# A change to a kernel

A Trainium2 kernel in raw Bass. Each change is traced through the code before it is run; then its result is given, and at the end why.

## The inputs

From the reference program:

~~~python
kernel_name = 'mk_flamingo_gated_d1_seqx_r4_e28f19'
~~~

The reference program's inputs, by name, type and shape:

~~~text
x: float32 [4, 512, 512]
itok_BxS_13_99985: int32 [4, 512]
ctx_2048: float32 [4, 512, 512]
g_xattn: float32 [1]
g_ffn: float32 [1]
L0_ffn_gate_w: float32 [512, 1536]
L0_ffn_up_w: float32 [512, 1536]
L0_ffn_down_w: float32 [1536, 512]
L0_ffn_gate_scale: float32 [1536]
L0_ffn_up_scale: float32 [1536]
L0_ffn_down_scale: float32 [512]
~~~

## The kernel

This version passes the check below. Parts that the changes do not touch are left out, as marked.

~~~python
from contextlib import ExitStack
import concourse.bass as bass
from concourse import mybir
F32, F16, BF16, I32 = mybir.dt.float32, mybir.dt.float16, mybir.dt.bfloat16, mybir.dt.int32
ALU = mybir.AluOpType
ACT = mybir.ActivationFunctionType
AX = mybir.AxisListType
RMAX = bass.bass_isa.ReduceOp.max
ds = bass.ds
P = 128
LN_EPS = 1e-5
VOCAB, EXPERTS = 25000, 4
PER_EXPERT = VOCAB // EXPERTS
X_SCALE = 2.0 ** 11
POW2_MASK = 0x7F800000
FP8_STEP = 2.0 ** 20
FP8_FLOOR = FP8_STEP * 2.0 ** -6 * (1 + 2.0 ** -19)
def build(nc, x, token_ids, ctx, g_xattn, g_ffn, gate_w, up_w, down_w, gate_scale, up_scale, down_scale, out):
    B, S, D = x.shape
    TOK = B * S
    TILES = TOK // P
    E = ctx.shape[0]
    KC = D // P
    INNER = gate_w.shape[1]
    IC = INNER // P
    STEPS = TILES + E - 1
    GROUPS = TOK // 512
    TPG = TILES // GROUPS
    SLABS = 3 * IC
    EARLY = 22
    EARLY_NORMS = 18
    MORE_GU = 26
    LAST_DOWN = 32
# ... lines 34 to 36 left out
    ROUNDS = TILES + STATS1_LEAD + STATS2_LAG
    assert E == EXPERTS and KC == 4 and D == 512 and IC == 3 * KC
    x_rows = x.rearrange("b s d -> (b s) d")
    out_rows = out.rearrange("b s d -> (b s) d")
# ... lines 41 to 45 left out
    with ExitStack() as stack:
        def sb(name, shape, dt):
            return stack.enter_context(nc.sbuf_tensor(name, shape, dt))
        def sem(name):
            return stack.enter_context(nc.semaphore(name))
# ... lines 51 to 124 left out
        us_rows = sb("us_rows", [IC, P], F32)
        gs = sb("gs", [P, IC], F32)
        us = sb("us", [P, IC], F32)
        dsc = sb("dsc", [P, D], F32)
        dsb = sb("dsb", [P, D], F32)
# ... lines 130 to 154 left out
        f_inv = sb("f_inv", [P, IC], F32)
        gate_mul = sb("gate_mul", [P, IC], F32)
        up_mul0 = sb("up_mul0", [P, IC], F32)
        up_mul = sb("up_mul", [P, IC], F32)
        bank = [stack.enter_context(nc.psum_tensor(f"bank{i}", [P, 512], F32)) for i in range(8)]
        Z, HT, XT, Y, X2T, SMALL = bank[0], bank[1], bank[2], bank[3], bank[4], bank[6]
        MT_SECOND = [bank[4], bank[3], bank[5], bank[7]]
        MT_NEXT = [bank[5], bank[7], bank[4]]
        MT_FIRST = [bank[5], bank[7], bank[0], bank[1]]
        ACC = [bank[0], bank[1], bank[2], bank[3]]
        GATE = [bank[5], bank[7]]
        UP = [bank[6], bank[4]]
        M_SUM = 192
# ... lines 168 to 185 left out
        scales_T = sem("scales_T")
        scales_done = sem("scales_done")
        tanh_done = sem("tanh_done")
        gates_done = sem("gates_done")
        ssq_done = sem("ssq_done")
        msum_done = sem("msum_done")
# ... lines 192 to 225 left out
        norm_done = sem("norm_done")
        fchain = sem("fchain")
        norms_read = sem("norms_read")
        b2_done = sem("b2_done")
        pool_f = sem("pool_f")
        binv_done = sem("binv_done")
        fscale_done = sem("fscale_done")
        gate_done = sem("gate_done")
        up_done = sem("up_done")
        sg_done = sem("sg_done")
        fuse_done = sem("fuse_done")
# ... lines 237 to 244 left out
        N_CONSTS = 14
        def slab_tile(g, t):
            v = X2[:, g, :, :, :, :] if isinstance(g, int) else X2[:, ds(g, 1), :, :, :, :]
            pat = "p a k t i -> p (a k t i)" if isinstance(g, int) else "p g a k t i -> p (g a k t i)"
            return v.rearrange(pat).bitcast(F32)[:, t * D:(t + 1) * D]
        def x2_part(tile, part):
            if isinstance(tile, int):
                return X2[:, tile // TPG, part, :, tile % TPG, :]
            return X2[:, ds(tile >> 2, 1), part, :, ds(tile & 3, 1), :].rearrange("p a k b i -> p (a k b) i")
        def x2_group(g, part, k):
            if isinstance(g, int):
                return X2[:, g, part, k, :, :].rearrange("p t i -> p (t i)")
            return X2[:, ds(g, 1), part, k, :, :].rearrange("p g t i -> p (g t i)")
        def slab_slot(n):
            return n % 2 if first_slab(6) <= n < EARLY else n % 4
        def slab_turn(n):
            return sum(slab_slot(m) == slab_slot(n) for m in range(n + 1))
        def slab_before(n):
            return max((m for m in range(n) if slab_slot(m) == slab_slot(n)), default=None)
        def gu_slab(a, k):
            return 2 * KC * a + k if 2 * KC * a + k < EARLY_NORMS else MORE_GU + k - 2
        def down_slab(c):
            return EARLY_NORMS + c if c < 2 * KC else LAST_DOWN + c - 2 * KC
        def experts(s, lo, code):
            if lo % 2 == 0:
                return code & 3, (code >> 2) & 3
            return (s - ((code >> 4) & 15)) & 3, code & 3
        def quantised(lo):
            return 0 if lo < 3 or lo >= STEPS else 1 if 6 <= lo < 12 or 14 <= lo < 18 else 2
        def first_slab(lo):
            return sum(quantised(i) for i in range(lo))
        def slot_of(n, lo, i):
            return slab_slot(n) if isinstance(n, int) else (first_slab(lo) + i) % 2
        def slabs_of(s, lo):
            return [s - lo + first_slab(lo) + i for i in range(quantised(lo))]
        def squared_of(s, lo):
            n = 2 if lo in (4, 5) else quantised(lo) if 6 <= lo < STEPS - 1 else 0
            return [s - lo + max(first_slab(lo) - 2, 0) + i for i in range(n)]
        def is_last_unit(g, c):
            return isinstance(g, int) and g == GROUPS - 1 and c == IC - 1
        def fuse_part(g, c, part):
            return last_parts[:, part, :] if is_last_unit(g, c) else (fh, fl)[part][:, c % 2, :]
        def xs_tile(tile):
            if isinstance(tile, int):
                return xs[:, tile, :]
            return xs[:, ds(tile, 1), :].rearrange("p a d -> p (a d)")
        def ln_col(r, which, i):
            if isinstance(r, int):
                return ln_tab[:, r, which, i:i + 1]
            return ln_tab[:, ds(r, 1), which, i:i + 1].rearrange("p a i -> p (a i)")
        block = stack.enter_context(nc.Block())
        @block.sync
        def _(sp):
# ... lines 298 to 305 left out
            def load_slab(n):
                if slab_before(n) is not None:
                    sp.wait_ge(sum_done, slab_before(n) + 1)
                for a in range(3):
                    for k in range(2 * KC):
                        if n == gu_slab(a, k):
                            src = (gate_v if k < KC else up_v)[:, k % KC, a * 512:(a + 1) * 512]
                for c in range(IC):
                    if n == down_slab(c):
                        src = down_v[:, c, :]
                sp.dma_start(ws[:, slab_slot(n)], src).then_inc(w_in[slab_slot(n)], 16)
# ... lines 317 to 323 left out
        def _(pool):
# ... lines 325 to 350 left out
            def gather(t, done):
                g.indirect_dma_start(out=xs[:, t, :], out_offset=None, in_=x_rows[:],
                                     in_offset=bass.IndirectOffsetOnAxis(ap=order[:, t:t + 1], axis=0)
                                     ).then_inc(done, 16)
            def ln_scalars(r, slot, lo, hi):
                rr = slice(r, r + 1) if isinstance(r, int) else ds(r, 1)
                pool.wait_ge(mv_done, r + 1)
                g.tensor_tensor(ln_tab[:, rr, lo:hi, 0], prep[:, slot:slot + 1, lo:hi, 1], ln_half[:, :, lo:hi],
                                ALU.pow).then_inc(ln_chain, 1)
                pool.wait_ge(ln_chain, r + 1)
                g.tensor_tensor(ln_tab[:, rr, lo:hi, 1], prep[:, slot:slot + 1, lo:hi, 0], ln_tab[:, rr, lo:hi, 0],
                                ALU.mult).then_inc(ln_done, 1)
            def step_scalars(s, tile):
                g.tensor_tensor(step_ln[:, ds(s, 1), :], ln_tab[:, ds(tile, 1), 0, :],
                                mask[:, ds(s, 1)].unsqueeze(2).to_broadcast([P, 1, 2]),
                                ALU.mult).then_inc(step_ln_done, 1)
            def next_scalars(s):
                code = g.value_load(walk[0:1, ds(s, 1)], min_val=0, max_val=4095)
                step_scalars(s + 1, (code >> 4) & 15)
# ... lines 370 to 392 left out
            def round_slab(n, slot):
                pool.wait_ge(big_done, n + 1)
                if not (isinstance(n, int) and n == 0):
                    pool.wait_ge(q_done, n)
                g.tensor_tensor(w_sum[:], ws[:, slot], w_big[:, slot], ALU.add).then_inc(sum_done, 1)
                pool.wait_ge(sum_done, n + 1)
                dst = W8[:, n, :] if isinstance(n, int) else W8[:, ds(n, 1), :].rearrange("p a n -> p (a n)")
                g.tensor_tensor(dst, w_sum[:], w_big[:, slot], ALU.subtract).then_inc(q_done, 1)
            def ffn_norm(i, lo, hi):
                pool.wait_ge(b2_done, i + 1)
                g.tensor_tensor(b_inv[:, lo:hi], b2c[:, lo:hi], mhalf[:, lo:hi], ALU.pow).then_inc(pool_f, 1)
                pool.wait_ge(pool_f, i + 1)
                g.tensor_scalar(f_top[:, lo:hi], b_inv[:, lo:hi], 2.0 ** 15 / 512, None,
                                ALU.mult).then_inc(binv_done, 1)
            def step(s, lo):
                if 1 <= lo < STEPS - 3:
                    pool.wait_ge(ln_done, s + 4)
                    next_scalars(s + 2)
                ln_scalars(s + STATS1_LEAD, lo % 2, 0 if lo + STATS1_LEAD < TILES else 1,
                           2 if lo >= STATS2_LAG else 1)
                slabs = slabs_of(s, lo)
                for i, n in enumerate(slabs):
                    if lo < STEPS - 1 or i == 0:
                        round_slab(n, slot_of(n, lo, i))
# ... lines 417 to 431 left out
            for t in range(TILES):
# ... lines 433 to 439 left out
                g.indirect_dma_start(out=out_rows[:], out_offset=bass.IndirectOffsetOnAxis(
                    ap=order[:, t:t + 1], axis=0), in_=xs[:, t, :], in_offset=None).then_inc(stored, 16)
            pool.wait_ge(stored, 16 * TILES)
        @block.scalar
        def _(act):
            a = nc.scalar
            def squares(e):
                act.wait_ge(ctx_in[e % 2], 16 * (e // 2 + 1))
                if e:
                    act.wait_ge(ssq_done, e)
                a.activation(junk[:], cs[:, e % 2].rearrange("p r d -> p (r d)"), ACT.Square,
                             accum_out=part_ssq[:, e:e + 1]).then_inc(ssq_done, 1)
            def expert_high(e, chunks, banks):
                act.wait_ge(mscale_done, e + 1)
                for k in chunks:
                    act.wait_ge(mT_done, KC * e + k + 1)
                    a.activation(Mh[:, (e * KC + k) * 512:(e * KC + k + 1) * 512], banks[k % len(banks)][:],
                                 ACT.Identity, scale=m_scale[:, e:e + 1]).then_inc(mhi_done, 1)
            def normalise(s, tile):
                act.wait_ge(step_ln_done, s + 1)
                if isinstance(s, int):
                    mul, add = step_ln[:, s, 0:1], step_ln[:, s, 1:2]
                else:
                    mul, add = (step_ln[:, ds(s, 1), i:i + 1].rearrange("p a i -> p (a i)") for i in range(2))
                a.activation(xn[:], xs_tile(tile), ACT.Identity, scale=mul, bias=add).then_inc(xn_done, 1)
            def x_high(s):
                act.wait_ge(xT_done, s + 1)
                a.activation(xTh[:], XT[:], ACT.Copy, scale=X_SCALE).then_inc(xhi_done, 1)
            def normalise2(tile):
                act.wait_ge(ln_done, tile + STATS2_LAG + STATS1_LEAD + 1)
                if not (isinstance(tile, int) and tile == 0):
                    act.wait_ge(x2T_done, tile)
                r = tile + STATS1_LEAD + STATS2_LAG
                a.activation(x2n[:], xs_tile(tile), ACT.Identity, scale=ln_col(r, 1, 0),
                             bias=ln_col(r, 1, 1)).then_inc(x2n_done, 1)
            def x2_high(tile, src):
                act.wait_ge(x2T_done, tile + 1)
                a.activation(x2_part(tile, 0), src[:].rearrange("p (k i) -> p k i", k=KC),
                             ACT.Copy, scale=X_SCALE).then_inc(x2hi_done, 1)
            def slab_abs(n, slot, count, before):
                act.wait_ge(w_in[slot], 16 * count)
                if before is not None:
                    act.wait_ge(q_done, before + 1)
                a.activation(w_big[:, slot], ws[:, slot], ACT.Abs, scale=FP8_STEP).then_inc(abs_done, 1)
            def slab_square(n, slot, count):
                act.wait_ge(q_done, n + 1)
                if not (isinstance(count, int) and count < 2):
                    act.wait_ge(norm_done, count - 1)
                w = W8[:, n, :] if isinstance(n, int) else W8[:, ds(n, 1), :].rearrange("p a n -> p (a n)")
                a.activation(sq[:, slot, :], w, ACT.Square).then_inc(sq_done, 1)
            def scale_down(c):
                act.wait_ge(fscale_done, 1 + c // (2 * KC))
                act.wait_ge(q_done, down_slab(c) + 1)
                w = W8[:, down_slab(c), :]
                a.activation(w, w, ACT.Copy, scale=f_inv[:, c:c + 1]).then_inc(scaled, 1)
# ... lines 495 to 500 left out
            a.activation(tgx[:], gx[:], ACT.Tanh).then_inc(tanh_done, 1)
            a.activation(tgf[:], gf[:], ACT.Tanh).then_inc(tanh_done, 1)
            normalise(0, 0)
            expert_high(1, range(2), MT_SECOND)
            x_high(0)
            expert_high(1, range(2, KC), MT_SECOND)
            squares(2)
            act.wait_ge(walk_done, 1)
            def step(s, lo):
                prev, nxt = lo >= 1, lo < STEPS - 1
                code = a.value_load(walk[0:1, ds(s, 1)], min_val=0, max_val=4095)
                e = code & 3
                if prev:
                    act.wait_ge(hT_done, s)
                    if lo >= 2:
                        act.wait_ge(y_done, s - 1)
                    a.activation(hTh[:], HT[:], ACT.Copy).then_inc(hhi_done, 1)
                if nxt:
                    act.wait_ge(xT_done, s + 1)
                    if lo >= 2:
                        act.wait_ge(x1_done, s - 1)
                    if lo == 0:
                        act.wait_ge(gathered[1], 32)
                    normalise(s + 1, (code >> 4) & 15)
                for i, n in enumerate(slabs_of(s, lo)):
                    slot = slot_of(n, lo, i)
                    if isinstance(n, int):
                        slab_abs(n, slot, slab_turn(n), slab_before(n))
                    else:
                        slab_abs(n, slot, (n - slot) >> 1, n - 2)
                if 1 <= lo < E - 1:
                    expert_high(lo + 1, range(KC - 1), MT_NEXT)
                act.wait_ge(z_done, s + 1)
                if prev:
                    act.wait_ge(h_done, s)
                a.activation(silu_z[:], Z[:], ACT.Silu, scale=z_scale[:, ds(e, 1)]).then_inc(silu_done, 1)
                if nxt:
                    x_high(s + 1)
                if 1 <= lo < E - 1:
                    expert_high(lo + 1, [KC - 1], MT_NEXT)
                if lo >= X2_LAG:
                    x2_high(s - X2_LAG, X2T)
                for i, n in enumerate(squared_of(s, lo)):
                    slab_square(n, (max(first_slab(lo) - 2, 0) + i) % 2, n)
                if lo + 1 >= X2_LAG:
                    normalise2(s + 1 - X2_LAG)
                if lo == 0:
                    squares(3)
            for s in range(6):
                step(s, s)
            with act.Fori(3, 6) as half:
                step(2 * half, 6)
                step(2 * half + 1, 7)
            step(12, 12)
            step(13, 13)
            with act.Fori(7, 9) as half:
                step(2 * half, 14)
                step(2 * half + 1, 15)
            step(STEPS - 1, STEPS - 1)
            def last_h_high():
                act.wait_ge(hT_done, STEPS)
                act.wait_ge(y_done, STEPS - 1)
                a.activation(hTh[:], HT[:], ACT.Copy).then_inc(hhi_done, 1)
            def gate_silu(g, c):
                act.wait_ge(gate_done, g * IC + c + 1)
                if isinstance(g, int) and g == 0 and c % (2 * KC) == 0:
                    act.wait_ge(fscale_done, 1 + c // (2 * KC))
                if not (isinstance(g, int) and g * IC + c < 2):
                    act.wait_ge(fuse_done, g * IC + c - 1)
                a.activation(sg[:, c % 2, :], GATE[c % 2][:], ACT.Silu,
                             scale=gate_mul[:, c:c + 1]).then_inc(sg_done, 1)
            def fuse_high(g, c):
                act.wait_ge(fuse_done, g * IC + c + 1)
                if not (isinstance(g, int) and g * IC + c < 2 or is_last_unit(g, c)):
                    act.wait_ge(down_done, g * IC + c - 1)
                a.activation(fuse_part(g, c, 0), fuse[:, c % 2, :], ACT.Copy).then_inc(fh_done, 1)
            def late_abs(c):
                for n in range(EARLY + 2 * c, min(EARLY + 2 * c + 2, SLABS)):
                    slab_abs(n, slab_slot(n), slab_turn(n), slab_before(n))
            def late_second(c):
                for i in range(2):
                    if 4 <= c < 7:
                        n = MORE_GU + 2 * (c - 4) + i
                        slab_square(n, i, EARLY_NORMS + n - MORE_GU)
                    if 2 <= c < 4:
                        scale_down(KC + 2 * (c - 2) + i)
                    if 7 <= c < 9:
                        scale_down(2 * KC + 2 * (c - 7) + i)
            last_h_high()
            late_abs(0)
            x2_high(TILES - 3, XT)
            gate_silu(0, 0)
            normalise2(TILES - 2)
            scale_down(0)
            fuse_high(0, 0)
            x2_high(TILES - 2, XT)
            normalise2(TILES - 1)
            scale_down(1)
            gate_silu(0, 1)
            x2_high(TILES - 1, XT)
            fuse_high(0, 1)
            late_abs(1)
            scale_down(2)
            scale_down(3)
            def group(g, first, last):
                for c in range(2, IC):
                    gate_silu(g, c)
                    if first:
                        late_abs(c)
                    fuse_high(g, c)
                    if first:
                        late_second(c)
                if not last:
                    for c in range(2):
                        gate_silu(g + 1, c)
                        fuse_high(g + 1, c)
            group(0, True, False)
            with act.Fori(1, GROUPS - 1) as gi:
                group(gi, False, False)
            group(GROUPS - 1, False, True)
        @block.vector
        def _(dve):
            v = nc.vector
            chained = [0]
            def link(ins, s_, count):
                count[0] += 1
                ins.then_inc(s_, 1)
                dve.wait_ge(s_, count[0])
            mcount = [0]
            def expert_scale(e, between=None):
                c = slice(e, e + 1)
                dve.wait_ge(msum_done, e + 1)
                src = X2T[:, 0:1] if e == 0 else SMALL[:, M_SUM + e:M_SUM + e + 1]
                link(v.tensor_scalar(m_sum[:, c], src, 2.0 ** -40, 2.0 ** 80,
                                     ALU.max, ALU.min), mchain, mcount)
                link(v.tensor_scalar(half_exp[:, c], m_sum[:, c].bitcast(I32), 24, None,
                                     ALU.arith_shift_right), mchain, mcount)
                link(v.tensor_scalar(m_exp[:, c], half_exp[:, c], -1.0, float(127 + 77), ALU.mult, ALU.add),
                     mchain, mcount)
                if between is not None:
                    between()
                link(v.tensor_scalar(m_scale[:, c].bitcast(I32), m_exp[:, c], 23, None,
                                     ALU.logical_shift_left), mchain, mcount)
                link(v.reciprocal(m_inv[:, c], m_scale[:, c]), mchain, mcount)
                v.tensor_scalar(z_scale[:, c], m_inv[:, c], 1.0 / X_SCALE, None, ALU.mult)
                v.tensor_scalar(h_scale[:, c], m_scale[:, c], 2.0 ** -24 / X_SCALE, None, ALU.mult)
                v.tensor_tensor(m_inv2[:, c], m_inv[:, c], m_inv[:, c], ALU.mult).then_inc(mscale_done, 1)
            def expert_y_scale(e):
                c = slice(e, e + 1)
                dve.wait_ge(mscale_done, e + 1)
                v.scalar_tensor_tensor(out=y_scale[:, c], in0=m_inv2[:, c], scalar=tgx24[:, 0:1], in1=m_inv[:, c],
                                       op0=ALU.mult, op1=ALU.mult)
            def prepare(slot, lo, hi):
                v.tensor_scalar(prep[:, slot, lo:hi, 0], mv[:, slot, lo:hi, 0], -1.0, None, ALU.mult)
                v.tensor_scalar(prep[:, slot, lo:hi, 1], mv[:, slot, lo:hi, 1], LN_EPS, None,
                                ALU.add).then_inc(mv_done, 1)
            dve.wait_ge(ids_in, 16)
            dve.wait_ge(consts, N_CONSTS)
            for j in range(1, E):
                ins = v.tensor_scalar(cge[:, j], ids[:], float((E - j) * PER_EXPERT), None, ALU.is_ge)
            link(ins, sort_v, chained)
            v.tensor_tensor(onehot[:], cge[:, 1:E + 1, :].rearrange("p e c -> p (e c)"),
                            cge[:, 0:E, :].rearrange("p e c -> p (e c)"), ALU.subtract).then_inc(onehot_done, 1)
            dve.wait_ge(counts_done, 1)
            total = SMALL[:, 64:128]
            link(v.tensor_tensor_scan(incl[:], ones64[:], total, 0.0, ALU.mult, ALU.add), sort_v, chained)
            link(v.tensor_tensor(base[:], incl[:], total, ALU.subtract), sort_v, chained)
            v.tensor_tensor(rank_e[:], SMALL[:, 0:64], base[:], ALU.add).then_inc(rank_read, 1)
            dve.wait_ge(rank_read, 1)
            link(v.tensor_tensor(rank_m[:], rank_e[:], onehot[:], ALU.mult), sort_v, chained)
            link(v.tensor_reduce(rank_f[:], rank_m[:].rearrange("p (e c) -> p c e", e=E), AX.X, ALU.add),
                 sort_v, chained)
            link(v.tensor_copy(rank_i[:], rank_f[:]), sort_v, chained)
            v.tensor_scalar(tile_i[:], rank_i[:], 7, None, ALU.arith_shift_right)
            link(v.tensor_scalar(row_i[:], rank_i[:], P - 1, None, ALU.bitwise_and), sort_v, chained)
            v.tensor_copy(row_f[:], row_i[:])
            v.tensor_copy(tile_f[:], tile_i[:]).then_inc(place_done, 1)
# ... lines 678 to 686 left out
            def copy_order():
                dve.wait_ge(order_mm, 1)
                v.tensor_copy(order[:], SMALL[:, 128:128 + TILES]).then_inc(order_done, 1)
            expert_scale(0, copy_order)
            starts = [base[:, e * TILES:e * TILES + 1] for e in range(1, E)]
            for e in range(1, E):
                ins = v.tensor_scalar(bound[:, e - 1:e], starts[e - 1], float(TOK - 1), float(P * e - P),
                                      ALU.min, ALU.add)
            link(ins, sort_v, chained)
            link(v.tensor_scalar(past[:], step128[:], bound[:, 0:1], None, ALU.is_gt), sort_v, chained)
            link(v.scalar_tensor_tensor(out=past2[:], in0=step128[:], scalar=bound[:, 1:2], in1=past[:],
                                        op0=ALU.is_gt, op1=ALU.add), sort_v, chained)
            link(v.scalar_tensor_tensor(out=e_of[:], in0=step128[:], scalar=bound[:, 2:3], in1=past2[:],
                                        op0=ALU.is_gt, op1=ALU.add), sort_v, chained)
            v.scalar_tensor_tensor(out=pos[:], in0=e_of[:], scalar=-float(P), in1=step_pos[:],
                                   op0=ALU.mult, op1=ALU.add).then_inc(sort_v, 1)
            chained[0] += 1
            dve.wait_ge(sort_v, chained[0])
            v.tensor_scalar(cnt[:], pos[:], starts[0], None, ALU.is_ge).then_inc(sort_v, 1)
            chained[0] += 1
            v.tensor_copy(walk_f[:], e_of[:])
            link(v.scalar_tensor_tensor(out=tile_of[:], in0=step128[:], scalar=1.0 / P, in1=e_of[:],
                                        op0=ALU.mult, op1=ALU.subtract), sort_v, chained)
            link(v.scalar_tensor_tensor(out=walk_f[:, 1:], in0=e_of[:, :-1], scalar=4.0, in1=walk_f[:, 1:],
                                        op0=ALU.mult, op1=ALU.add), sort_v, chained)
            link(v.scalar_tensor_tensor(out=walk_f[:, :-1], in0=tile_of[:, 1:], scalar=16.0, in1=walk_f[:, :-1],
                                        op0=ALU.mult, op1=ALU.add), sort_v, chained)
            link(v.scalar_tensor_tensor(out=walk_f[:, 1:], in0=tile_of[:, :-1], scalar=256.0, in1=walk_f[:, 1:],
                                        op0=ALU.mult, op1=ALU.add), sort_v, chained)
            v.tensor_scalar(last_f[:], tile_of[:, STEPS - 1:STEPS], 64.0, e_of[:, STEPS - 1:STEPS], ALU.mult, ALU.add)
            link(v.tensor_copy(walk[:], walk_f[:]), sort_v, chained)
            v.tensor_scalar(walk_last[:], last_f[:], 4.0, None, ALU.mult).then_inc(walk_done, 1)
            dve.wait_ge(gathered[0], 16)
            v.bn_stats(stats[:, 0, 0, :], xs[:, 0, :]).then_inc(stats_done, 1)
# ... lines 721 to 734 left out
            def expert_low(e, chunks, banks):
                dve.wait_ge(mscale_done, e + 1)
                for k in chunks:
                    w = slice((e * KC + k) * 512, (e * KC + k + 1) * 512)
                    dve.wait_ge(mhi_done, KC * e + k + 1)
                    v.scalar_tensor_tensor(out=Ml[:, w], in0=banks[k % len(banks)][:], scalar=m_scale[:, e:e + 1],
                                           in1=Mh[:, w], op0=ALU.mult, op1=ALU.subtract).then_inc(mlo_done, 1)
            def slab_big(n, slot):
                dve.wait_ge(abs_done, n + 1)
                v.tensor_scalar(w_big[:, slot], w_big[:, slot], FP8_FLOOR, None, ALU.max).then_inc(big_done, 1)
            def tile_stats(slot, which, tile):
                return v.bn_stats(stats[:, slot, which, :], xs_tile(tile))
            def aggregate(r, slot, lo, hi):
                dve.wait_ge(stats_done, r + 1)
                if not (isinstance(r, int) and r < STATS1_LEAD):
                    dve.wait_ge(ln_done, r - 1)
                dve.nop(nofuse=True)
                for i in range(lo, hi):
                    ins = v.bn_aggr(mv[:, slot, i, :], stats[:, slot, i, :])
                ins.then_inc(aggregated, 1)
                dve.wait_ge(aggregated, r + 1)
                dve.nop(nofuse=True)
                prepare(slot, lo, hi)
            def x_low(dst, src, high, ready, n):
                dve.wait_ge(ready, n)
                return v.scalar_tensor_tensor(out=dst, in0=src, scalar=X_SCALE, in1=high, op0=ALU.mult,
                                              op1=ALU.subtract)
            def x2_low(tile, src):
                return x_low(x2_part(tile, 1), src[:].rearrange("p (k i) -> p k i", k=KC), x2_part(tile, 0),
                             x2hi_done, tile + 1)
            def h_low(s, lo):
                dve.wait_ge(hhi_done, s + 1)
                if lo >= 1:
                    dve.wait_ge(y_done, s)
                v.tensor_tensor(hTl[:], HT[:], hTh[:], ALU.subtract).then_inc(hlo_done, 1)
            expert_scale(1)
            expert_low(0, range(KC), MT_FIRST)
            dve.wait_ge(scales_T, 1)
            v.tensor_copy(gs[:], SMALL[:, 160:160 + IC])
            v.tensor_copy(us[:], SMALL[:, 176:176 + IC]).then_inc(scales_done, 1)
            dve.wait_ge(gathered[1], 32)
            tile_stats(1, 0, 1).then_inc(stats_done, 1)
            aggregate(1, 1, 0, 1)
            x_low(xTl[:], XT[:], xTh[:], xhi_done, 1).then_inc(xlo_done, 1)
            def add_expert(s, e, tile, xn_reads):
                dve.wait_ge(y_done, s + 1)
                if xn_reads is not None:
                    dve.wait_ge(xn_done, xn_reads)
                row = xs_tile(tile)
                v.scalar_tensor_tensor(out=row, in0=Y[:], scalar=y_scale[:, ds(e, 1)], in1=row,
                                       op0=ALU.mult, op1=ALU.add).then_inc(x1_done, 1)
            fcount, nread = [0], [0]
            def ffn_norms(norms, a0, a1):
                if a0 == 0:
                    dve.wait_ge(scales_done, 1)
                    dve.wait_ge(norm_done, EARLY_NORMS)
                    v.tensor_copy(late_norms[:, 0:2 * KC], SMALL[:, 4 * KC * KC:4 * KC * KC + 2 * KC])
                for a in range(a0, a1):
                    src = norms[:, (a - a0) * 2 * KC * KC:(a - a0 + 1) * 2 * KC * KC]
                    ins = v.tensor_reduce(col_ssq[:, :, a * KC:(a + 1) * KC],
                                          src.rearrange("p (w k j) -> p w j k", w=2, k=KC), AX.X, ALU.add)
                link(ins, norms_read, nread)
                c = slice(a0 * KC, a1 * KC)
                v.tensor_tensor(nn[:, c], col_ssq[:, 0, c], col_ssq[:, 1, c], ALU.mult)
                link(v.tensor_tensor(gu[:, c], gs[:, c], us[:, c], ALU.mult), fchain, fcount)
                link(v.tensor_tensor(gu2[:, c], gu[:, c], gu[:, c], ALU.mult), fchain, fcount)
                link(v.tensor_tensor(b2[:, c], nn[:, c], gu2[:, c], ALU.mult), fchain, fcount)
                v.tensor_scalar(b2c[:, c], b2[:, c], 1e-30, 1e38, ALU.max, ALU.min).then_inc(b2_done, 1)
            def ffn_scales(i, a0, a1):
                c = slice(a0 * KC, a1 * KC)
                dve.wait_ge(binv_done, i + 1)
                link(v.tensor_scalar(f_scale[:, c].bitcast(I32), f_top[:, c].bitcast(I32), POW2_MASK, None,
                                     ALU.bitwise_and), fchain, fcount)
                v.tensor_scalar(gate_mul[:, c], gs[:, c], 1.0 / X_SCALE, None, ALU.mult)
                link(v.tensor_scalar(up_mul0[:, c], us[:, c], 1.0 / X_SCALE, None, ALU.mult), fchain, fcount)
                v.tensor_tensor(up_mul[:, c], up_mul0[:, c], f_scale[:, c], ALU.mult)
                v.reciprocal(f_inv[:, c], f_scale[:, c]).then_inc(fscale_done, 1)
            def round_stats(s, lo):
                if lo == 0:
                    dve.wait_ge(gathered[3], 48)
                if lo == 3:
                    dve.wait_ge(gathered[4], 48)
                if lo == 6:
                    dve.wait_ge(gathered[5], 96)
                first, last = (0 if lo + STATS1_LEAD < TILES else 1), (2 if lo >= STATS2_LAG else 1)
                slot = lo % 2
                if first == 0:
                    ins = tile_stats(slot, 0, s + STATS1_LEAD)
                if last == 2:
                    dve.wait_ge(x1_done, s - 1)
                    ins = tile_stats(slot, 1, s - STATS2_LAG)
                ins.then_inc(stats_done, 1)
                aggregate(s + STATS1_LEAD, slot, first, last)
            def product_h(s, lo, e):
                dve.wait_ge(silu_done, s + 1)
                if lo >= 1:
                    dve.wait_ge(hT_done, s)
                v.scalar_tensor_tensor(out=h[:], in0=Z[:], scalar=h_scale[:, ds(e, 1)], in1=silu_z[:],
                                       op0=ALU.mult, op1=ALU.mult).then_inc(h_done, 1)
            def first_step(code):
                expert_low(1, range(KC), MT_SECOND)
                tile_stats(2, 0, 2).then_inc(stats_done, 1)
                aggregate(2, 2, 0, 1)
                product_h(0, 0, code & 3)
                x_low(xTl[:], XT[:], xTh[:], xhi_done, 2).then_inc(xlo_done, 1)
                h_low(0, 0)
                expert_scale(2)
                dve.wait_ge(gathered[2], 16)
                tile_stats(3, 0, 3).then_inc(stats_done, 1)
                aggregate(3, 3, 0, 1)
                dve.wait_ge(tanh_done, 2)
                v.tensor_scalar(tgx24[:], tgx[:], 2.0 ** 24, None, ALU.mult).then_inc(gates_done, 1)
                dve.wait_ge(gates_done, 1)
                expert_y_scale(0)
                expert_y_scale(1)
            def step(s, lo, code):
                if lo == 0:
                    return first_step(code)
                prev, nxt = lo >= 1, lo < STEPS - 1
                e, e_prev = experts(s, lo, code)
                tile_prev = (code >> 8) & 15 if lo % 2 == 0 else (s - 1 - e_prev) & 15
                if lo >= 2:
                    h_low(s - 1, lo - 1)
                if lo in (2, 3):
                    round_stats(2 * lo - 4, 2 * lo - 4)
                if lo >= 3:
                    round_stats(s, lo)
                for i, n in enumerate(slabs_of(s, lo)):
                    slab_big(n, slot_of(n, lo, i))
                if lo + 1 < E:
                    expert_y_scale(lo + 1)
                    expert_low(lo + 1, range(KC - 1), MT_NEXT)
                product_h(s, lo, e)
                if nxt:
                    x_low(xTl[:], XT[:], xTh[:], xhi_done, s + 2).then_inc(xlo_done, 1)
                if lo + 1 < E:
                    expert_low(lo + 1, [KC - 1], MT_NEXT)
                if lo >= X2_LAG:
                    x2_low(s - X2_LAG, X2T).then_inc(x2lo_done, 1)
                if lo == STEPS - 1:
                    ffn_norms(SMALL, 0, 2)
                if prev:
                    add_expert(s - 1, e_prev, tile_prev, s + 2 if nxt else None)
                if lo + 2 < E:
                    expert_scale(lo + 2)
                if lo == 2:
                    round_stats(1, 1)
                if lo == 4:
                    v.tensor_scalar(dsb[:], dsc[:], tgf[:, 0:1], None, ALU.mult).then_inc(gates_done, 1)
            def two_steps(half, lo):
                code = v.value_load(walk[0:1, ds(2 * half, 1)], min_val=0, max_val=4095)
                step(2 * half, lo, code)
                if lo < STEPS - 1:
                    step(2 * half + 1, lo + 1, code)
            for half in range(3):
                two_steps(half, 2 * half)
            with dve.Fori(3, 6) as half:
                two_steps(half, 6)
            two_steps(6, 12)
            with dve.Fori(7, 9) as half:
                two_steps(half, 14)
            two_steps(STEPS // 2, STEPS - 1)
            last = v.value_load(walk_last[0:1, 0:1], min_val=0, max_val=4095)
            h_low(STEPS - 1, STEPS - 1)
            dve.wait_ge(x1_done, STEPS - 1)
            tile_stats(1, 1, TILES - 2).then_inc(stats_done, 1)
            aggregate(STEPS + STATS1_LEAD, 1, 1, 2)
            ffn_scales(0, 0, 2)
            def late_slabs(c):
                for n in range(EARLY + 2 * c, min(EARLY + 2 * c + 2, SLABS)):
                    slab_big(n, slab_slot(n))
            def late_norm(c):
                dve.wait_ge(norm_done, EARLY_NORMS + 2 * (c - 4))
                v.tensor_copy(late_norms[:, 2 * KC * (c - 4):2 * KC * (c - 3)],
                              GATE[(c + 1) % 2][:, 0:2 * KC]).then_inc(norm_read, 1)
            def unit_fuse(g, c):
                u = g * IC + c
                dve.wait_ge(up_done, u + 1)
                dve.wait_ge(sg_done, u + 1)
                if not (isinstance(g, int) and g * IC + c < 2):
                    dve.wait_ge(fl_done, u - 1)
                v.scalar_tensor_tensor(out=fuse[:, c % 2, :], in0=UP[c % 2][:], scalar=up_mul[:, c:c + 1],
                                       in1=sg[:, c % 2, :], op0=ALU.mult, op1=ALU.mult).then_inc(fuse_done, 1)
            def unit_low(g, c):
                u = g * IC + c
                if not (isinstance(g, int) and g * IC + c < 2 or is_last_unit(g, c)):
                    dve.wait_ge(down_done, u - 1)
                dve.wait_ge(fh_done, u + 1)
                v.tensor_tensor(fuse_part(g, c, 1), fuse[:, c % 2, :], fuse_part(g, c, 0),
                                ALU.subtract).then_inc(fl_done, 1)
            x2_low(TILES - 3, XT).then_inc(x2lo_done, 1)
            late_slabs(0)
            unit_fuse(0, 0)
            add_expert(STEPS - 1, (last >> 2) & 3, (last >> 8) & 15, None)
            dve.wait_ge(x1_done, STEPS)
            tile_stats(0, 1, TILES - 1).then_inc(stats_done, 1)
            aggregate(STEPS + STATS1_LEAD + 1, 0, 1, 2)
            unit_low(0, 0)
            x2_low(TILES - 2, XT).then_inc(x2lo_done, 1)
            unit_fuse(0, 1)
            x2_low(TILES - 1, XT).then_inc(acc_free, TPG)
            unit_low(0, 1)
            late_slabs(1)
            def group(g, first, last):
                for c in range(2, IC):
                    unit_fuse(g, c)
                    if first and 5 <= c < 8:
                        late_norm(c)
                    unit_low(g, c)
                    if first:
                        late_slabs(c)
                    if first and c == 7:
                        dve.wait_ge(norm_read, 3)
                        ffn_norms(late_norms, 2, 3)
                        ffn_scales(1, 2, 3)
                if not last:
                    unit_fuse(g + 1, 0)
                    unit_low(g + 1, 0)
                for t in range(TPG):
                    if t < TPG - 1 or last:
                        dve.wait_ge(acc_done, g * (TPG - 1) + t + 1)
                    else:
                        dve.wait_ge(down_done, g * IC + IC)
                    v.tensor_tensor(slab_tile(g, t), ACC[t][:], dsb[:], ALU.mult).then_inc(acc_free, 1)
                    if last:
                        dve.wait_ge(acc_free, TPG + g * TPG + t + 1)
                        v.tensor_tensor(xs[:, g * TPG + t, :], xs[:, g * TPG + t, :], slab_tile(g, t),
                                        ALU.add).then_inc(added_last, 1)
                if not last:
                    unit_fuse(g + 1, 1)
                    unit_low(g + 1, 1)
            group(0, True, False)
            with dve.Fori(1, GROUPS - 1) as gi:
                group(gi, False, False)
            group(GROUPS - 1, False, True)
        @block.tensor
        def _(pe):
            t_ = nc.tensor
            def transpose4(dst, src, done):
                for k in range(KC):
                    ins = t_.matmul(dst[:, k * P:(k + 1) * P], src[:, k * P:(k + 1) * P], ident[:],
                                    is_transpose=True, start=(k == 0), stop=(k == KC - 1))
                ins.then_inc(done, 1)
            pe.wait_ge(consts, N_CONSTS)
            pe.wait_ge(onehot_done, 1)
            t_.matmul(SMALL[:, 0:64], below[:], onehot[:], start=True, stop=True)
            t_.matmul(SMALL[:, 64:128], ones[:], onehot[:], start=True, stop=True).then_inc(counts_done, 1)
            def expert_turn(e, chunks, banks):
                pe.wait_ge(ctx_in[e % 2], 16 * (e // 2 + 1))
                for k in chunks:
                    if e == 1 and k == 0:
                        pe.wait_ge(mscale_done, 1)
                    if e == 1 and k >= 2:
                        pe.wait_ge(mlo_done, k - 1)
                    if e >= 2 and k == 0:
                        pe.wait_ge(mlo_done, KC * e)
                    if e >= 2 and k == KC - 1:
                        pe.wait_ge(mlo_done, KC * e + 1)
                    for r in range(KC):
# ... lines 994 to 996 left out
            def expert_sum(e):
                pe.wait_ge(ssq_done, e + 1)
                if e == 1:
                    pe.wait_ge(order_done, 1)
                if e == 2:
                    pe.wait_ge(scales_done, 1)
                if e >= 1:
                    pe.wait_ge(mscale_done, e)
                dst = X2T[:, 0:1] if e == 0 else SMALL[:, M_SUM + e:M_SUM + e + 1]
                t_.matmul(dst, ones32[:], part_ssq[:, e:e + 1], start=True,
                          stop=True).then_inc(msum_done, 1)
# ... lines 1008 to 1028 left out
            def product(dst, e, high, low, done):
                n = 0
                for k in range(KC):
                    mh = Mh[:, ds(e * (KC * 512) + k * 512, 512)]
                    ml = Ml[:, ds(e * (KC * 512) + k * 512, 512)]
                    for lhs, rhs in ((high, mh), (high, ml), (low, mh)):
                        ins = t_.matmul(dst[:], lhs[:, k * P:(k + 1) * P], rhs, start=(n == 0), stop=(n == 3 * KC - 1))
                        n += 1
                ins.then_inc(done, 1)
            def turn_h(s):
                pe.wait_ge(h_done, s + 1)
                transpose4(HT, h, hT_done)
            def turn_x2(tile, dst):
                pe.wait_ge(x2n_done, tile + 1)
                if not (isinstance(tile, int) and tile == 0):
                    pe.wait_ge(x2lo_done, tile)
                transpose4(dst, x2n, x2T_done)
            def product_y(s, e):
                pe.wait_ge(hlo_done, s + 1)
                if not (isinstance(s, int) and s == 0):
                    pe.wait_ge(x1_done, s)
                product(Y, e, hTh, hTl, y_done)
# ... lines 1051 to 1078 left out
            def norms(n, count, slot, dst, col):
                pe.wait_ge(sq_done, count + 1)
                if isinstance(n, int) and n == 0:
                    pe.wait_ge(mscale_done, E)
                for j in range(KC):
                    out_col = dst[:, col + j:col + j + 1] if isinstance(col, int) else dst[:, ds(col + j, 1)]
                    ins = t_.matmul(out_col, sq[:, slot, j * P:(j + 1) * P], ones[:, 0:1], start=True, stop=True)
                ins.then_inc(norm_done, 1)
# ... lines 1087 to 1091 left out
            def late_norms_of(c):
                pe.wait_ge(sg_done, c)
                for i in range(2):
                    norms(MORE_GU + 2 * (c - 5) + i, EARLY_NORMS + 2 * (c - 5) + i, i, GATE[(c + 1) % 2], i * KC)
            def gate_up(g, c):
                a, j = c // KC, c % KC
                if isinstance(g, int) and g == 0 and 6 <= c < 9:
                    pe.wait_ge(norm_read, c - 5)
                for dst, first, free, done in ((GATE, 0, sg_done, gate_done), (UP, KC, fuse_done, up_done)):
                    if not (isinstance(g, int) and g * IC + c < 2):
                        pe.wait_ge(free, g * IC + c - 1)
                    for k in range(KC):
                        w = W8[:, gu_slab(a, first + k), j * P:(j + 1) * P]
                        for part in range(2):
                            ins = t_.matmul(dst[c % 2][:], w, x2_group(g, part, k), start=(k == 0 and part == 0),
                                            stop=(k == KC - 1 and part == 1))
                    ins.then_inc(done, 1)
            def down_tile(g, c, t):
                for part in range(2):
                    ins = t_.matmul(ACC[t][:], fuse_part(g, c, part)[:, t * P:(t + 1) * P], W8[:, down_slab(c), :],
                                    start=(c == 0 and part == 0), stop=(c == IC - 1 and part == 1))
                return ins
            def down(g, c):
                pe.wait_ge(fl_done, g * IC + c + 1)
                if isinstance(g, int) and g == 0:
                    pe.wait_ge(scaled, c + 1)
                for t in range(TPG):
                    if c == 0:
                        pe.wait_ge(acc_free, g * TPG + t + 1)
                    ins = down_tile(g, c, t)
                    if c == IC - 1 and t < TPG - 1:
                        ins.then_inc(acc_done, 1)
                ins.then_inc(down_done, 1)
# ... lines 1125 to 1137 left out
            def group(g, first):
                for c in range(3 if first else 2, IC):
                    gate_up(g, c)
                    if first and 5 <= c < 8:
                        late_norms_of(c)
                    down(g, c - 1)
                gate_up(g + 1, 0)
                down(g, IC - 1)
                gate_up(g + 1, 1)
                down(g + 1, 0)
# ... lines 1148 to 1166 left out
_INS = ["x", "itok_BxS_13_99985", "ctx_2048", "g_xattn", "g_ffn", "L0_ffn_gate_w", "L0_ffn_up_w", "L0_ffn_down_w",
        "L0_ffn_gate_scale", "L0_ffn_up_scale", "L0_ffn_down_scale"]
def kernel(**inputs):
# ... lines 1170 to 1174 left out
    for name in _INS:
        a = np.ascontiguousarray(inputs[name])
        arrays["in_" + name] = a
        args.append(nc.dram_tensor("in_" + name, a.shape, mybir.dt.from_np(a.dtype), kind="ExternalInput").ap())
    args.append(nc.dram_tensor("out_0", inputs["x"].shape, mybir.dt.float32, kind="ExternalOutput").ap())
# ... lines 1180 to 1183 left out
~~~

## The check

Each version is built for the chip and then run in the instruction-level simulator with its race detector on. The run must end, and the outputs must be finite and agree with the reference within bounds. A version can fail by a data race, a semaphore race, a deadlock, NaN or inf, wrong values, a read of memory that it has not written, or a refusal by the build. The simulator fills memory that was never written with NaN and refuses most reads of bytes that still belong to an earlier tile.

## Change 1, to the kernel above

~~~diff
--- before.py
+++ after.py
@@ -563,8 +563,8 @@
                 a.activation(hTh[:], HT[:], ACT.Copy).then_inc(hhi_done, 1)
             def gate_silu(g, c):
                 act.wait_ge(gate_done, g * IC + c + 1)
-                if isinstance(g, int) and g == 0 and c % (2 * KC) == 0:
-                    act.wait_ge(fscale_done, 1 + c // (2 * KC))
+                if isinstance(g, int) and g == 0 and c == 0:
+                    act.wait_ge(gates_done, 2)
                 if not (isinstance(g, int) and g * IC + c < 2):
                     act.wait_ge(fuse_done, g * IC + c - 1)
                 a.activation(sg[:, c % 2, :], GATE[c % 2][:], ACT.Silu,
@@ -584,8 +584,8 @@
                         slab_square(n, i, EARLY_NORMS + n - MORE_GU)
                     if 2 <= c < 4:
                         scale_down(KC + 2 * (c - 2) + i)
-                    if 7 <= c < 9:
-                        scale_down(2 * KC + 2 * (c - 7) + i)
+                    if 8 <= c < 10:
+                        scale_down(2 * KC + 2 * (c - 8) + i)
             last_h_high()
             late_abs(0)
             x2_high(TILES - 3, XT)
@@ -805,8 +805,7 @@
                 dve.wait_ge(binv_done, i + 1)
                 link(v.tensor_scalar(f_scale[:, c].bitcast(I32), f_top[:, c].bitcast(I32), POW2_MASK, None,
                                      ALU.bitwise_and), fchain, fcount)
-                v.tensor_scalar(gate_mul[:, c], gs[:, c], 1.0 / X_SCALE, None, ALU.mult)
-                link(v.tensor_scalar(up_mul0[:, c], us[:, c], 1.0 / X_SCALE, None, ALU.mult), fchain, fcount)
+                dve.wait_ge(gates_done, 2)
                 v.tensor_tensor(up_mul[:, c], up_mul0[:, c], f_scale[:, c], ALU.mult)
                 v.reciprocal(f_inv[:, c], f_scale[:, c]).then_inc(fscale_done, 1)
             def round_stats(s, lo):
@@ -880,6 +879,9 @@
                 if lo == 2:
                     round_stats(1, 1)
                 if lo == 4:
+                    dve.wait_ge(scales_done, 1)
+                    v.tensor_scalar(gate_mul[:], gs[:], 1.0 / X_SCALE, None, ALU.mult)
+                    v.tensor_scalar(up_mul0[:], us[:], 1.0 / X_SCALE, None, ALU.mult)
                     v.tensor_scalar(dsb[:], dsc[:], tgf[:, 0:1], None, ALU.mult).then_inc(gates_done, 1)
             def two_steps(half, lo):
                 code = v.value_load(walk[0:1, ds(2 * half, 1)], min_val=0, max_val=4095)
@@ -911,6 +913,8 @@
                 u = g * IC + c
                 dve.wait_ge(up_done, u + 1)
                 dve.wait_ge(sg_done, u + 1)
+                if isinstance(g, int) and g == 0 and c % (2 * KC) == 0:
+                    dve.wait_ge(fscale_done, 1 + c // (2 * KC))
                 if not (isinstance(g, int) and g * IC + c < 2):
                     dve.wait_ge(fl_done, u - 1)
                 v.scalar_tensor_tensor(out=fuse[:, c % 2, :], in0=UP[c % 2][:], scalar=up_mul[:, c:c + 1],
~~~

### Trace

1. The hunks, in order.
 - Hunk 1, `gate_silu` on ACT: the wait on `fscale_done` (1 at c=0, 2 at c=8) becomes one wait `gates_done >= 2` at g=0, c=0. It guards the read of `gate_mul`.
 - Hunk 2, `late_second` on ACT: `scale_down(8..11)` moves from c=7,8 to c=8,9. It touches `W8`, `f_inv` and `scaled`.
 - Hunk 3, `ffn_scales` on DVE: the writes of `gate_mul` and `up_mul0` go, with one `fchain` link. A wait `gates_done >= 2` comes in.
 - Hunk 4, DVE `step`, lo=4: a wait on `scales_done`, then full-width writes of `gate_mul` and `up_mul0` in front of the `dsb` write, which increments `gates_done`.
 - Hunk 5, `unit_fuse` on DVE: a wait on `fscale_done` at g=0, c=0 and c=8.

2. Is the lo=4 block emitted exactly once? `two_steps(half, 2 * half)` for half in 0..2 gives lo = 0..5. The Fori bodies give lo = 6,7 and 14,15, and the other calls give 12, 13 and STEPS-1. So lo=4 occurs once, outside any loop. In the printed lines `gates_done` gets 1 in `first_step` (`tgx24`) and 2 from the `dsb` write. The value 2 therefore means that `dsb` has completed.

3. Are `gs` and `us` valid there? They are written by the copies from `SMALL[:, 160:...]` and `SMALL[:, 176:...]`, and the second increments `scales_done`. Both stand before the first step on DVE, and the new `dve.wait_ge(scales_done, 1)` covers the read after write. All 12 columns are copied, so the full-width reads touch no unwritten bytes. Operands are fp32 SBUF tiles with an immediate, legal on this engine.

4. Does `gates_done = 2` also cover `gate_mul` and `up_mul0`, which carry no increment? They are issued on DVE ahead of `dsb`. The Trainium skill's PSUM page describes the VectorE queue as strict FIFO, and its VectorE page leaves data visibility to a semaphore. Here the semaphore rides on the last of three queued instructions and every consumer waits for it. ACT waits before `gate_silu(0,0)`; DVE waits in `ffn_scales` before reading `up_mul0`. The kernel's own `prepare` has the same shape: Pool reads both `prep` fields after the one `mv_done`. The three new neighbours write different tensors and read none of each other's outputs.

5. `ffn_scales` after the removal: which waits went away? The `up_mul0` link waited on `fchain` for itself, and through it for `f_scale`. The first link, on the `f_scale` write, still does `count[0] += 1; then_inc; wait_ge`, so `up_mul` and `f_inv` read `f_scale` after its own wait. `fcount` is a Python counter that advances with emitted increments, so the later `fchain` values stay in step. `up_mul0` is covered by the `gates_done` wait. `ffn_scales(0,...)` runs after the step with STEPS-1, long after lo=4 on the same queue, so that wait cannot block. For i=1 it is already met.

6. Who protects `up_mul` now? Formerly DVE reached `unit_fuse(0,0)` by way of `sg_done`, whose ACT producer had waited for `fscale_done`. That chain is gone. Hunk 5 supplies `fscale_done >= 1` at c=0 and `>= 2` at c=8. The `up_mul` write directly precedes the `f_inv` reciprocal that increments, so it is covered by the queue order of step 4. Columns 0:8 belong to i=0 and 8:12 to i=1; c=1..7 follow the first wait and c=9..11 the second. Later groups, including the `g + 1` call from group 0, run after these on DVE.

 Can the c=8 wait hang? `ffn_scales(1, 2, 3)` is emitted at c=7 ahead of `unit_fuse(0, 8)`. It needs `norm_read` 3, which DVE's own `late_norm` gives at c=5,6,7, and `binv_done` 2 from Pool's `ffn_norm`. The Pool call site is left out, but it is untouched and depends on `b2_done`, also untouched.

7. With the ACT wait gone at c=8, can `gate_silu(0,8)` meet the norms in GATE[0] (bank 5)? PE writes the c=7 norms into `GATE[(7+1)%2]`, which is bank 5; DVE copies them and raises `norm_read` to 3. `gate_up(0,8)` waits `norm_read >= 3` before its matmuls, and ACT waits `gate_done >= 9`. That read is ordered behind DVE's copy. The `sg` slot 0 write still waits `fuse_done >= 7`, meaning unit 6 has been consumed. `gate_mul[:, 8:9]` was written at lo=4, so nothing writes it meanwhile.

8. Does the earlier `gate_silu(0,0)` expose a bank? It waits `gate_done >= 1`, reads bank 5 and writes `sg` slot 0. UP[0] is bank 6, which is also `SMALL`, read by `ffn_norms(SMALL, 0, 2)`. PE's entry code before group 0 is left out and unchanged. For its first two units `gate_up` waits for neither `sg_done` nor `fuse_done`, so ACT's old wait could not have ordered the writes of `gate_up(0,0)`. `gate_up(0,2)` needs both `sg_done >= 1` and `fuse_done >= 1`, the latter behind all of `ffn_scales(0)`.

9. Moved `scale_down`: is there a cycle with `down`? The `scaled` order stays 0,1,2,3 then 4,5 (c=2), 6,7 (c=3), 8,9 (c=8), 10,11 (c=9). PE in group 0 runs `gate_up(0,9)`, then `down(0,8)`, waiting `scaled >= 9`.
 - ACT at c=8: `gate_silu` needs `gate_done` 9; `fuse_high` needs `fuse_done` 9 and `down_done` 7 (from `down(0,6)`); then `scale_down(8)`, `(9)`.
 - DVE at c=8: `unit_fuse` needs `up_done` 9, `sg_done` 9, `fscale_done` 2. None depends on `down(0,8)`.
 - PE `gate_up(0,9)` needs `sg_done` 8 and `fuse_done` 8, already reachable.
 - ACT at c=9 needs `gate_done` 10, `fuse_done` 10, `down_done` 8 (from `down(0,7)`, which waits `scaled` 8). Then `scale_down(10)`, `(11)` precede `gate_silu(0,10)`. `down(0,9)` needs `scaled` 10, already there from c=8; `down(0,10)` and `down(0,11)` get 11 and 12 from c=9.
 No edge points back.

10. Are the slabs ready and private? `down_slab(8..11)` is 32..35, needing `q_done` 33..36. `late_abs` reaches 34,35 at c=6, and `late_slabs(6)` follows on DVE, ahead of these waits. Late squares read 26..31 only, so the in-place ACT write of 32..35 meets no square. `f_inv[:, 8:12]` is read after `fscale_done >= 2`, since `scale_down` keeps `1 + c // 8`.

11. Values are unchanged: `gate_mul = gs / X_SCALE` and `up_mul = up_mul0 * f_scale`, from the same inputs with the same roundings. No allocation changes.

12. Weighing: no fault is found in the printed lines. The riskiest new access is ACT's read of `gate_mul` on the strength of the `dsb` increment, two DVE instructions later. It is closed by `act.wait_ge(gates_done, 2)` with that increment behind both writes in one FIFO. Next comes `up_mul` in `unit_fuse(0,8)`, closed by hunk 5's own wait. What remains is the hidden code, chiefly another use of `gates_done`. The forecast is a pass.

Verdict before the run: it passes the check (chance of passing: 91 in 100).

### Result

The version passed the check. It also gave the right result on a Trainium2 chip.

## Why change 1 passed

A near version failed with a data race:

~~~text
RaceCondition: Single-core race (core 0)
READ(up_mul) without proper synchronization with prior op WRITE(up_mul) which is DVE instruction #325, but this READ is only synchronized with DVE instructions through #324.
Prior Instruction I-3336 : DVE TensorTensor wait:S[gates_done]>=2 out=[dt.float32@up_mul_set:[[12, 128], [1, 8]]] in=[dt.float32@up_mul0_set:[[12, 128], [1, 8]], dt.float32@f_scale_set:[[12, 128], [1, 8]]] op=AluOpType.mult 
[cut]
~~~

From that version to this one:

~~~diff
--- before.py
+++ after.py
@@ -914,4 +914,6 @@
                 dve.wait_ge(up_done, u + 1)
                 dve.wait_ge(sg_done, u + 1)
+                if isinstance(g, int) and g == 0 and c % (2 * KC) == 0:
+                    dve.wait_ge(fscale_done, 1 + c // (2 * KC))
                 if not (isinstance(g, int) and g * IC + c < 2):
                     dve.wait_ge(fl_done, u - 1)
~~~

The change could most easily break at DVE's own read of `up_mul` in `unit_fuse(0, 0)`. `ffn_scales(0, 0, 2)` writes columns 0:8 of `up_mul`, and its next instruction, the `f_inv` reciprocal, increments `fscale_done`.

In the passing kernel the order ran through ACT. `gate_silu(0, 0)` waited for `fscale_done` and then raised `sg_done`, on which `unit_fuse` waits. Hunk 1 replaces that wait by `gates_done >= 2`, a value reached at lo=4, before `up_mul` is written. `sg_done >= 1` then says nothing about `up_mul`. ACT's `scale_down(0)` does wait for `fscale_done`, but stands after `gate_silu(0, 0)`.

Hunk 5 puts `dve.wait_ge(fscale_done, 1 + c // (2 * KC))` in front of the read. The near version lacks just those lines. Its message names I-3336, a DVE TensorTensor of width 8 with `wait:S[gates_done]>=2`. That is the `up_mul` write of `ffn_scales(0, 0, 2)`, instruction #325, while the read is synchronized only through #324. The reader is likely `unit_fuse(0, 0)`.

The deciding rule is in the message and the Trainium skill's VectorE page: queue order on DVE does not make a read after write safe. The page's measurements name a semaphore as one remedy, beside an intervening DVE op; the race detector did not accept the instructions in between and asked for synchronization. The c == 8 half of the wait covers columns 8:12 in the same way (that part alone: not run).

The trace in hindsight. The forecast was right. Step 6 decided it: it saw that the `sg_done` chain was gone and closed `up_mul` with hunk 5's wait at c=0 and c=8. Step 12 ranked ACT's read of `gate_mul` above `up_mul`; the near version's message shows that `up_mul` is where the missing line bites. The pass settles for the simulator that the reads of `gate_mul` and `up_mul0` are ordered, and that the moved `scale_down` calls make no cycle; the right result was also obtained on a chip. Steps 6, 8 and 12 leaned on left-out lines: the Pool call of `ffn_norm`, PE's entry code, and other uses of `gates_done`.

To carry over. When a wait on one engine is replaced by an earlier one, list the reads on other engines that were ordered only through it, the writer's own engine included. For the race detector such a read after write on VectorE needs an explicit drain or a semaphore wait that follows from the write, either directly, as in hunk 5, or through another engine, as before the change.
